# Reschedule of the layer-0 row-maximum score jobs across the two auxiliary PSUM banks

A Trainium2 kernel in raw Bass, reviewed for correctness before it was run.

## The reference

~~~python
import numpy as np
import jax
import jax.numpy as jnp
def _softmax(x, axis=-1):
    return jax.nn.softmax(x, axis=axis)
def _gelu(x):
    return jax.nn.gelu(x, approximate=True)
def _silu(x):
    return jax.nn.silu(x)
def _sigmoid(x):
    return jax.nn.sigmoid(x)
def _layernorm(x, axis=-1, eps=1e-5):
    m = jnp.mean(x, axis=axis, keepdims=True)
    v = jnp.var(x, axis=axis, keepdims=True)
    return (x - m) / jnp.sqrt(v + eps)
def _scatter_add(tgt, idx, src, axis=0):
    return tgt.at[idx].add(src)
def _segment_sum(src, seg, n):
    return jax.ops.segment_sum(src, seg, n)
kernel_name = 'mk_conv_seq_d2_conv_nchw256_95fe4f'
def setup_inputs(seed: int = 0):
    np.random.seed(seed)
    _w = jnp.asarray
    def _rec_inputs():
        import jax
        import jax.numpy as jnp
        _gk = jax.random.key(seed)
        x = -0.0002928 + 1 * jax.random.normal(jax.random.fold_in(_gk, 1), (4, 256, 64, 64), jnp.float32)
        return x
    x = _rec_inputs()
    def _L0_conv_setup():
        import jax, jax.numpy as jnp
        import numpy as np
        B, C, H, W = (4, 256, 64, 64)
        CQK = C // 8
        key = jax.random.key(seed)
        ks = jax.random.split(key, 4)
        scale = 0.02
        x = jax.random.normal(ks[0], (B, C, H, W), dtype=jnp.float32)
        Wq = jax.random.normal(ks[1], (CQK, C), dtype=jnp.float32) * scale
        bq = jnp.zeros((CQK,), dtype=jnp.float32)
        Wk = jax.random.normal(ks[2], (CQK, C), dtype=jnp.float32) * scale
        bk = jnp.zeros((CQK,), dtype=jnp.float32)
        Wv = jax.random.normal(ks[3], (C, C), dtype=jnp.float32) * scale
        bv = jnp.zeros((C,), dtype=jnp.float32)
        gamma = jnp.ones((1,), dtype=jnp.float32)
        return {'x': x, 'Wq': Wq, 'bq': bq, 'Wk': Wk, 'bk': bk, 'Wv': Wv, 'bv': bv, 'gamma': gamma}
    _L0_conv_all = _L0_conv_setup()
    _L0_conv_in = {k: v for k, v in _L0_conv_all.items() if k in ('Wq', 'bq', 'Wk', 'bk', 'Wv', 'bv', 'gamma', )}
    del _L0_conv_all
    def _L1_conv_setup():
        import jax, jax.numpy as jnp
        import numpy as np
        B, C, H, W = (8, 256, 64, 64)
        def conv1x1(x, w, b):
            return jnp.einsum('oc,nchw->nohw', w, x) + b[None, :, None, None]
        def maxpool2(x):
            return jax.lax.reduce_window(x, -jnp.inf, jax.lax.max, (1, 1, 2, 2), (1, 1, 2, 2), 'VALID')
        key = jax.random.key(seed)
        ks = jax.random.split(key, 10)
        d = C // 8
        dv = C // 2
        s = 0.05
        return {'x': jax.random.normal(ks[0], (B, C, H, W), jnp.float32), 'theta_w': jax.random.normal(ks[1], (d, C), jnp.float32) * s, 'theta_b': jax.random.normal(ks[2], (d,), jnp.float32) * s, 'phi_w': jax.random.normal(ks[3], (d, C), jnp.float32) * s, 'phi_b': jax.random.normal(ks[4], (d,), jnp.float32) * s, 'g_w': jax.random.normal(ks[5], (dv, C), jnp.float32) * s, 'g_b': jax.random.normal(ks[6], (dv,), jnp.float32) * s, 'out_w': jax.random.normal(ks[7], (C, dv), jnp.float32) * s, 'out_b': jax.random.normal(ks[8], (C,), jnp.float32) * s, 'gamma': jnp.array([0.3], jnp.float32)}
    _L1_conv_all = _L1_conv_setup()
    _L1_conv_in = {k: v for k, v in _L1_conv_all.items() if k in ('theta_w', 'theta_b', 'phi_w', 'phi_b', 'g_w', 'g_b', 'out_w', 'out_b', 'gamma', )}
    del _L1_conv_all
    return {
        "x": x,
        "L0_conv_Wq": _L0_conv_in["Wq"],
        "L0_conv_bq": _L0_conv_in["bq"],
        "L0_conv_Wk": _L0_conv_in["Wk"],
        "L0_conv_bk": _L0_conv_in["bk"],
        "L0_conv_Wv": _L0_conv_in["Wv"],
        "L0_conv_bv": _L0_conv_in["bv"],
        "L0_conv_gamma": _L0_conv_in["gamma"],
        "L1_conv_theta_w": _L1_conv_in["theta_w"],
        "L1_conv_theta_b": _L1_conv_in["theta_b"],
        "L1_conv_phi_w": _L1_conv_in["phi_w"],
        "L1_conv_phi_b": _L1_conv_in["phi_b"],
        "L1_conv_g_w": _L1_conv_in["g_w"],
        "L1_conv_g_b": _L1_conv_in["g_b"],
        "L1_conv_out_w": _L1_conv_in["out_w"],
        "L1_conv_out_b": _L1_conv_in["out_b"],
        "L1_conv_gamma": _L1_conv_in["gamma"],
    }
def reference(x, L0_conv_Wq, L0_conv_bq, L0_conv_Wk, L0_conv_bk, L0_conv_Wv, L0_conv_bv, L0_conv_gamma, L1_conv_theta_w, L1_conv_theta_b, L1_conv_phi_w, L1_conv_phi_b, L1_conv_g_w, L1_conv_g_b, L1_conv_out_w, L1_conv_out_b, L1_conv_gamma):
    import jax
    import jax.numpy as jnp
    def _L0_conv_ref(x, Wq, bq, Wk, bk, Wv, bv, gamma):
        import jax, jax.numpy as jnp
        import numpy as np
        B, C, H, W = (4, 256, 64, 64)
        CQK = C // 8
        b, c, h, w = x.shape
        n = h * w
        xf = x.reshape(b, c, n)
        q = jnp.einsum('oc,bcn->bon', Wq, xf) + bq[:, None]
        k = jnp.einsum('oc,bcn->bon', Wk, xf) + bk[:, None]
        v = jnp.einsum('oc,bcn->bon', Wv, xf) + bv[:, None]
        scores = jnp.einsum('bci,bcj->bij', q, k)
        attn = jax.nn.softmax(scores, axis=1)
        out = gamma * jnp.einsum('bcn,bnm->bcm', v, attn) + xf
        return out.reshape(b, c, h, w)
    def _L1_conv_ref(x, theta_w, theta_b, phi_w, phi_b, g_w, g_b, out_w, out_b, gamma):
        import jax, jax.numpy as jnp
        import numpy as np
        B, C, H, W = (8, 256, 64, 64)
        def conv1x1(x, w, b):
            return jnp.einsum('oc,nchw->nohw', w, x) + b[None, :, None, None]
        def maxpool2(x):
            return jax.lax.reduce_window(x, -jnp.inf, jax.lax.max, (1, 1, 2, 2), (1, 1, 2, 2), 'VALID')
        n, c, h, w = x.shape
        N, M = (h * w, h // 2 * (w // 2))
        theta = conv1x1(x, theta_w, theta_b).reshape(n, c // 8, N).transpose(0, 2, 1)
        phi = maxpool2(conv1x1(x, phi_w, phi_b)).reshape(n, c // 8, M)
        energy = jnp.einsum('nid,ndj->nij', theta, phi)
        attention = jax.nn.softmax(energy, axis=-1)
        g = maxpool2(conv1x1(x, g_w, g_b)).reshape(n, c // 2, M)
        out = jnp.einsum('ncj,nij->nci', g, attention)
        out = out.reshape(n, c // 2, h, w)
        out = conv1x1(out, out_w, out_b)
        return gamma * out + x
    def _gn(v, G=32, eps=1e-5):
        B_, C_, H_, W_ = v.shape
        g = v.reshape(B_, G, C_ // G, H_, W_)
        m = jnp.mean(g, axis=(2, 3, 4), keepdims=True)
        s = jnp.var(g, axis=(2, 3, 4), keepdims=True)
        return ((g - m) / jnp.sqrt(s + eps)).reshape(v.shape)
    def _ln_c(v, eps=1e-6):
        m = jnp.mean(v, axis=1, keepdims=True)
        s = jnp.var(v, axis=1, keepdims=True)
        return (v - m) / jnp.sqrt(s + eps)
    def _ln_t(v, eps=1e-5):
        m = jnp.mean(v, axis=-1, keepdims=True)
        s = jnp.var(v, axis=-1, keepdims=True)
        return (v - m) / jnp.sqrt(s + eps)
    def _to_tokens(v):
        B_, C_, H_, W_ = v.shape
        return v.reshape(B_, C_, H_ * W_).transpose(0, 2, 1)
    def _from_tokens(t, like):
        B_, C_, H_, W_ = like.shape
        return t.transpose(0, 2, 1).reshape(B_, C_, H_, W_)
    x = _L0_conv_ref(x, L0_conv_Wq, L0_conv_bq, L0_conv_Wk, L0_conv_bk, L0_conv_Wv, L0_conv_bv, L0_conv_gamma)
    x = _L1_conv_ref(x, L1_conv_theta_w, L1_conv_theta_b, L1_conv_phi_w, L1_conv_phi_b, L1_conv_g_w, L1_conv_g_b, L1_conv_out_w, L1_conv_out_b, L1_conv_gamma)
    return x
_drawn_inputs = setup_inputs
def setup_inputs(seed=0):
    import zlib
    import numpy as np
    out = dict(_drawn_inputs(seed))
    spreads = {'L0_conv_bq': (0.0, 0.8), 'L0_conv_bk': (0.0, 0.8), 'L0_conv_bv': (0.0, 0.1)}
    factors = {'L0_conv_Wq': 4.597,
     'L0_conv_Wk': 4.713,
     'L0_conv_Wv': 4.238,
     'L1_conv_theta_b': 8.0,
     'L1_conv_phi_b': 8.0,
     'L1_conv_g_b': 6.535,
     'L1_conv_out_b': 3.998}
    for name, (base, spread) in spreads.items():
        noise = np.random.default_rng([zlib.crc32(name.encode()), seed]).standard_normal(out[name].shape)
        drawn = base * np.exp(spread * noise) if base else spread * noise
        out[name] = jnp.asarray(drawn.astype(out[name].dtype))
    for name, factor in factors.items():
        out[name] = (out[name] * factor).astype(out[name].dtype)
    return out
~~~

## The kernel before

This version passed the check below.

Parts that the change does not touch are left out, as marked.

~~~python
from collections import namedtuple
from contextlib import ExitStack
import concourse.bass as bass
from concourse import mybir
B, C, N = 4, 256, 4096
P = 128
DK = C // 8
DV = C // 2
CT = C // P
R3 = 3 * DK
CH = 512
NCH = N // CH
SUBS = CH // P
IMG_W = 64
PW = IMG_W // 2
KT = (N // P, N // 4 // P)
KC = (N // CH, N // 4 // CH)
VT = (CT, 1)
WCOLS = 2 * P + C + DV
W_KQ, W_V, W_G = (0, P), 2 * P, 2 * P + C
COL_KQ, COL_BV, COL_BG, COL_BO, COL_G0, COL_G1 = (0, 1), 2, 4, 5, 7, 8
NCOLS = 9
PHASE = NCH * KT[0], NCH * KT[1]
IMAGE = sum(PHASE)
TILES = B * IMAGE
RING = 4
SRING = 3
AHEAD, SPLIT_AHEAD, SUM_AHEAD = 3, 2, 2
QSLOTS = 12
ASLOTS, PSLOTS = 4, 2
X0, X1, Y, S0, S1, S2, O0, A = range(8)
Job = namedtuple("Job", "name l b c k")
Entry = namedtuple("Entry", "place job")
def tile_no(l, b, n, t=0):
    return b * IMAGE + l * PHASE[0] + n * KT[l] + t
def tile_at(g):
    b, r = divmod(g, IMAGE)
    l = int(r >= PHASE[0])
    n, t = divmod(r - l * PHASE[0], KT[l])
    return l, b, n, t
def chunk_no(l, b, n):
    return (2 * b + l) * NCH + n
def chunk_before(l, b, n):
    k = chunk_no(l, b, n) - 1
    return (k // NCH % 2, k // (2 * NCH), k % NCH) if k >= 0 else None
def wide(l, b, n):
    return l == 0 and n < NCH - 1
def gated(l, b):
    return l == 1 or b == 0
def begin_step(h, ahead):
    l, b, _, _ = tile_at(h)
    return max(h - ahead, tile_no(l, b, 0) if gated(l, b) else 0)
def begun_at(g, ahead):
    return [h for h in range(g, min(g + ahead + 1, TILES)) if begin_step(h, ahead) == g]
def make_plan():
    before, during, bank = {}, {}, {}
    def on(job, at):
        bank[job] = at
        return job
    def maxima(l, b, n, kc, sub, at):
        return on(Job("ST", l, b, n, kc * SUBS + sub), at)
    def project0(b, c, banks):
        k, v0, v1 = banks
        return (on(Job("K0", 0, b, c, 0), k), Job("K0L", 0, b, c, 0),
                on(Job("V0", 0, b, c, 0), v0), Job("V0L", 0, b, c, 0),
                on(Job("V0", 0, b, c, 1), v1), Job("V0L", 0, b, c, 1))
    def rounding(l, b, c):
        return [Job("X", l, b, c, 0)] + [Job("XL", l, b, c, k) for k in range(CT)]
    def put(g, place, *jobs):
        for job in jobs:
            during.setdefault(g, []).append(Entry(place, job))
    turn = [X1, Y, S0, S1, S2]
    st_turn = [X0, O0, A]
    begin = [*rounding(0, 0, 0), *rounding(0, 0, 1)]
    for c in range(NCH):
        k, kl, v0, vl0, v1, vl1 = project0(0, c, [turn[(3 * c + i) % len(turn)] for i in range(3)])
        st = [maxima(0, 0, 0, c - 1, s, st_turn[(4 * c + s) % 3]) for s in range(SUBS)] if c else []
        begin += st[:2] + [k, v0, kl] + st[2:] + [vl0, v1, vl1]
        if c + 2 < NCH:
            begin += rounding(0, 0, c + 2)
    begin += [maxima(0, 0, 0, NCH - 1, s, (X0, O0, A, X1)[s]) for s in range(SUBS)]
    begin.append(on(Job("M", 0, 0, 0, 0), X0))
    before[0] = begin
    for b in range(B):
        more = b + 1 < B
        for n in range(NCH):
            g = tile_no(0, b, n)
            prev = chunk_before(0, b, n)
            if prev is not None:
                if wide(*prev):
                    for k in range(SUBS):
                        put(g + 1 + k, 1, Job("R", *prev, k))
                    put(g + 1 + SUBS, 1, Job("D2", *prev, 0))
                else:
                    put(g, 1, on(Job("D2", *prev, 0), X1))
                if prev[0] == 0:
                    c, h = prev[2], g + 1 + SUBS
                    put(h + 1, 1, Job("N", *prev, 0))
                    put(h + 3, 1, Job("N", *prev, 1))
                    put(h + 5, 1, Job("X", 1, b, c, 0))
                    put(h + 6, 1, Job("XL", 1, b, c, 0))
                    put(h + 8, 1, Job("XL", 1, b, c, 1))
                    put(h + 10, 1, on(Job("K1", 1, b, c, 0), X1))
                    put(h + 11, 1, Job("K1K", 1, b, c, 0), Job("K1Q", 1, b, c, 0))
                    put(h + 12, 1, Job("K1M", 1, b, c, 0), Job("K1L", 1, b, c, 0))
                    put(h + 13, 3, on(Job("G1", 1, b, c, 0), X1))
                    put(h + 15, 1, on(Job("T1", 1, b, c, 0), X1))
                    put(h + 16, 1, Job("T1L", 1, b, c, 0))
                else:
                    for k in range(CT):
                        put(g + 3 + 2 * k, 1, on(Job("Z", *prev, k), X1))
                        put(g + 3 + 1 + 2 * k, 1, Job("ZA", *prev, k))
            put(g + 22, 1, Job("XB", 0, b, n, 0))
            if n + 1 < NCH:
                steps = sorted(([(t, 3 if t else 1, X0) for t in range(25)]
                         + [(t, 1, X1) for t in (8, 11, 14, 22, 23, 24, 25)]), key=lambda e: e[:2])
                for i, (t, place, at) in enumerate(steps):
                    put(g + t, place, maxima(0, b, n + 1, i // SUBS, i % SUBS, at))
                put(g + 27, 1, Job("M", 0, b, n + 1, 0))
            else:
                for i, (t, place, at) in enumerate([(t, 3, X0) for t in range(28)]):
                    put(g + t, place, maxima(1, b, i // SUBS, 0, i % SUBS, at))
                if more:
                    for c in range(2):
                        put(g + 20 + 5 * c, 1, Job("X", 0, b + 1, c, 0))
                        put(g + 21 + 5 * c, 1, Job("XL", 0, b + 1, c, 0))
                        put(g + 23 + 5 * c, 1, Job("XL", 0, b + 1, c, 1))
            if wide(0, b, n):
                put(g + KT[0] - SUM_AHEAD, 3, Job("PL", 0, b, n, 0))
            if wide(0, b, n):
                put(g + KT[0], 1, on(Job("D1", 0, b, n, 0), X1))
            else:
                put(g + KT[0] - 1, 2, on(Job("D1", 0, b, n, 0), X1))
        last, c = (0, b, NCH - 1), NCH - 1
        d2 = on(Job("D2", *last, 0), X0)
        k1, g1 = on(Job("K1", 1, b, c, 0), X0), on(Job("G1", 1, b, c, 0), S0)
        t1 = on(Job("T1", 1, b, c, 0), S0)
        st = [maxima(1, b, 0, 1, s, (X1, Y, S1, S2)[s]) for s in range(SUBS)]
        m0 = on(Job("M", 1, b, 0, 0), X1)
        add = [Job("N", *last, k) for k in range(CT)]
        rnd = rounding(1, b, c)
        k1k, k1q, k1m, k1l = (Job(name, 1, b, c, 0) for name in ("K1K", "K1Q", "K1M", "K1L"))
        t1l = Job("T1L", 1, b, c, 0)
        if more:
            k0, k0l, v00, v00l, v01, v01l = project0(b + 1, 0, (S1, Y, S0))
            k1_, k1_l, v10, v10l, v11, v11l = project0(b + 1, 1, (S2, X1, S1))
            k2, k2l, v20, v20l, v21, v21l = project0(b + 1, 2, (O0, Y, X1))
            before[tile_no(1, b, 0)] = [
                d2, k0, v00, *add, v01, *rnd, k0l, v00l, v01l, k1_, v10, k1_l, v10l, v11, v11l,
                k1, *rounding(0, b + 1, 2), k1k, g1, k1m, t1, *rounding(0, b + 1, 3), *st, k2, v20, m0,
                k1q, k1l, t1l, k2l, v20l]
        else:
            before[tile_no(1, b, 0)] = [d2, *add, *rnd, k1, k1k, g1, k1m, t1, *st, m0, k1q, k1l, t1l]
        for n in range(NCH):
            g = tile_no(1, b, n)
            if n:
                prev = (1, b, n - 1)
                put(g, 1, on(Job("D2", *prev, 0), X0))
                for k in range(CT):
                    put(g + 2 + 2 * k, 3, on(Job("Z", *prev, k), X0))
                    put(g + 2 + 1 + 2 * k, 3, Job("ZA", *prev, k))
                if n + 1 < NCH:
                    put(g, 1, Job("M", 1, b, n + 1, 0))
                if n in (4, 5):
                    for i in range(2):
                        put(g + 5 + i, 1, maxima(1, b, NCH - 1, 0, 2 * (n - 4) + i, X1))
            else:
                for s in range(SUBS):
                    put(g + s, 3, maxima(1, b, 1, 1, s, X0))
                put(g + 5, 1, Job("M", 1, b, 1, 0))
            put(g + KT[1] - 1, 2, on(Job("D1", 1, b, n, 0), X0))
            if n + 2 < NCH:
                for s, (t, place) in enumerate(((4, 3), (5, 3), (6, 3), (7, 3))):
                    put(g + t, place, maxima(1, b, n + 2, 1, s, Y))
            if more:
                if n < NCH - 1:
                    for s, (t, place, at) in enumerate(((2, 3, Y), (3, 3, Y), (5, 3, X0), (6, 3, X0))):
                        put(g + t, place, maxima(0, b + 1, 0, n, s, at))
                if n == NCH - 2:
                    for s in range(SUBS):
                        put(g + 4 + s, 3, maxima(0, b + 1, 0, NCH - 1, s, Y))
                if n == NCH - 1:
                    put(g, 1, Job("M", 0, b + 1, 0, 0))
        if more:
            g = tile_no(1, b, 0)
            put(g, 1, v21)
            put(g + 1, 1, v21l)
            k_at = {3: 2, 4: 8 + 3, 5: 16 + 4, 6: 32 + 1, 7: 40 + 1}
            v_at = {3: (5, 8), 4: (8 + 6, 16 + 1), 5: (24, 24 + 3),
                    6: (PHASE[1] + 8, PHASE[1] + 11), 7: (PHASE[1] + 14, PHASE[1] + 17)}
            for c in range(3, NCH):
                k, kl, v0, vl0, v1, vl1 = project0(b + 1, c, (X1, X1, X1))
                put(g + k_at[c], 3, k)
                put(g + k_at[c] + 2, 1, kl)
                put(g + v_at[c][0], 3, v0)
                put(g + v_at[c][0] + 2, 1, vl0)
                put(g + v_at[c][1], 3, v1)
                put(g + v_at[c][1] + 2, 1, vl1)
            for c, t in ((4, 4), (5, 8 + 4), (6, 16 + 5), (7, 24 + 6)):
                put(g + t, 1, Job("X", 0, b + 1, c, 0))
                put(g + t, 3, Job("XL", 0, b + 1, c, 0))
                put(g + t + 2, 1, Job("XL", 0, b + 1, c, 1))
    tail = (1, B - 1, NCH - 1)
    end = [on(Job("D2", *tail, 0), X0)]
    end += [on(Job("Z", *tail, k), (X0, X1)[k]) for k in range(CT)] + [Job("ZA", *tail, k) for k in range(CT)]
    for entries in during.values():
        entries.sort(key=lambda e: e.place)
    return before, during, end, bank
BEFORE, DURING, END, BANK = make_plan()
def job_order():
    for g in range(TILES):
        for job in BEFORE.get(g, ()):
            yield job
        for entry in DURING.get(g, ()):
            yield entry.job
    for job in END:
        yield job
USE, USES = {}, [0] * 8
ROUND, HIGH = {}, {}
LAST_READ = []
ROW_OF = {}
for _job in job_order():
    if _job in BANK:
        USE[_job] = USES[BANK[_job]]
        USES[BANK[_job]] += 1
    if _job.name == "X":
        ROUND[_job] = len(ROUND)
        LAST_READ.append(Job("G1", 1, _job.b, _job.c, 0) if _job.l else Job("V0", 0, _job.b, _job.c, 1))
    if _job.name in ("M", "D2") and _job not in BANK and not (_job.name == "D2" and wide(*_job[1:4])):
        ROW_OF[_job] = sum(j.name == _job.name for j in ROW_OF)
    if _job.name in ("K0", "V0", "K1Q", "K1K", "T1"):
        HIGH[_job] = len(HIGH)
LAST_MAX, LAST_ON_Y, LAST_ON = {}, {}, {}
for _job in job_order():
    if _job.name == "ST":
        LAST_MAX[_job[1:4]] = _job
    if BANK.get(_job) == Y:
        LAST_ON_Y[_job.b + 1 if _job.l else _job.b] = _job
for _g, _jobs in BEFORE.items():
    for _job in _jobs:
        if _job in BANK and BANK[_job] >= S0:
            LAST_ON[_g, BANK[_job]] = _job
def build(nc, x_d, w_d, wo_d, cols_d, y_d):
    f32, f32r = mybir.dt.float32, mybir.dt.float32r
    ALU, ACT, AX = mybir.AluOpType, mybir.ActivationFunctionType, mybir.AxisListType
    x_v = x_d.rearrange("b (t p) n -> p (b t) n", p=P)
    y_v = y_d.rearrange("b (t p) n -> p (b t) n", p=P)
    w_v = w_d.rearrange("(t p) m -> p t m", p=P)
    spill_v = nc.dram_tensor("spill", [B, C, N], f32, kind="Internal").ap().rearrange("b (t p) n -> p (b t) n", p=P)
    ctx = ExitStack()
    with ctx:
        def sb(name, shape, dt=f32):
            return ctx.enter_context(nc.sbuf_tensor(name, shape, dt))
        def pb(name):
            return ctx.enter_context(nc.psum_tensor(name, [P, CH], f32))
        def sem(name):
            return ctx.enter_context(nc.semaphore(name))
        xa = [sb(f"xa{i}", [P, CT, CH]) for i in range(ASLOTS)]
        xp = [sb(f"xp{i}", [P, CT, CH]) for i in range(PSLOTS)]
        keys = (sb("keys0", [P, KT[0] * P], f32r), sb("keys1", [P, KT[1] * P], f32r))
        queries = sb("queries", [P, QSLOTS, CH], f32r)
        vh = (sb("vh0", [P, KT[0], C], f32r), sb("vh1", [P, KT[1], DV], f32r))
        vl = (sb("vl0", [P, KT[0], C], f32r), sb("vl1", [P, KT[1], DV], f32r))
        prob = sb("prob", [P, RING, CH])
        prob_h = sb("prob_h", [P, RING, CH], f32r)
        prob_l = sb("prob_l", [P, RING, CH], f32r)
        xh = [sb(f"xh{i}", [P, CT, CH], f32r) for i in range(2)]
        xl = [sb(f"xl{i}", [P, CT, CH], f32r) for i in range(2)]
        w_sb = prob[:, :, :].rearrange("p i c -> p (i c)")[:, 0:CT * WCOLS].rearrange("p (t m) -> p t m", t=CT)
        wh = sb("wh", [P, CT, WCOLS], f32r)
        wl = sb("wl", [P, CT, WCOLS], f32r)
        wo = sb("wo", [DV, C])
        cols = sb("cols", [P, NCOLS])
        gbv = sb("gbv", [P, CT])
        cb = sb("cb", [P, CT])
        ident = sb("ident", [P, P])
        ident_r = sb("ident_r", [P, P], f32r)
        ones = sb("ones", [P, 1])
        mx0 = sb("mx0", [P, SUBS, KC[0]])
        mx1 = sb("mx1", [P, NCH, SUBS, KC[1]])
        nm_wide = sb("nm_wide", [P, SUBS, R3 + 2], f32r)
        nm_cols, nm_turned = sb("nm_cols", [P, DK], f32r), sb("nm_turned", [P, DK])
        psums, psums_l = sb("psums", [P, CH], f32r), sb("psums_l", [P, CH], f32r)
        ones_r = sb("ones_r", [P, P], f32r)
        rsum = sb("rsum", [P, SUBS])
        osb = sb("osb", [P, CT, CH])
        zc = sb("zc", [P, CT, CH])
        gpool = sb("gpool", [P, P])
        ppool = sb("ppool", [2 * DK, P])
        s_ps = [pb(f"s_ps{i}") for i in range(SRING)]
        o_ps = [pb(f"o_ps{i}") for i in range(2)]
        acc = pb("acc")
        aux = (pb("aux0"), pb("aux1"), o_ps[1], *s_ps, o_ps[0], acc)
        w_in, cols_in = sem("w_in"), sem("cols_in")
        xa_in = [sem(f"xa_in{i}") for i in range(ASLOTS)]
        xa_out = [sem(f"xa_out{i}") for i in range(ASLOTS)]
        xp_in = [sem(f"xp_in{i}") for i in range(PSLOTS)]
        pool_setup, dve_setup, act_setup, pe_setup = (
            sem("pool_setup"), sem("dve_setup"), sem("act_setup"), sem("pe_setup"))
        s_full, p_ready, ph_ready, pl_ready = sem("s_full"), sem("p_ready"), sem("ph_ready"), sem("pl_ready")
        av_done, acc_done = sem("av_done"), sem("acc_done")
        full = [sem(f"full{i}") for i in range(len(aux))]
        free = [sem(f"free{i}") for i in range(len(aux))]
        xh_ready, xl_ready, high_ready = sem("xh_ready"), sem("xl_ready"), sem("high_ready")
        xb_ready, x1_ready, y_ready = sem("xb_ready"), sem("x1_ready"), sem("y_ready")
        ppool_ready, key1_ready = sem("ppool_ready"), sem("key1_ready")
        mx_chain, rsum_ready, normed = sem("mx_chain"), sem("rsum_ready"), sem("normed")
        nm_turn, nm_in = sem("nm_turn"), sem("nm_in")
        low_sums, inverted = sem("low_sums"), sem("inverted")
        psums_ready, o_act, o_dve = sem("psums_ready"), sem("o_act"), sem("o_dve")
        def chunk(n):
            return slice(n * CH, (n + 1) * CH)
        def q_slot(l, b, n):
            return chunk_no(l, b, n) % QSLOTS
        def image0(b, n):
            return b * NCH + n
# ... lines 317 to 334 left out
        KQ_K, KQ_Q, NM = slice(0, 2 * DK), slice(2 * DK, R3), slice(R3, R3 + 2)
        Q_PAD = slice(2 * DK, P)
# ... lines 337 to 444 left out
        def _(act):
# ... lines 446 to 464 left out
            def copy_o(l, b, n):
                act.wait_ge(av_done, tile_no(l, b, n, KT[l] - 1) + 1)
                prev = chunk_before(l, b, n)
                if prev is not None:
                    if prev[0] == 0:
                        act.wait_ge(x1_ready, CT * image0(*prev[1:]) + CT)
# ... lines 471 to 473 left out
            def copy_acc(l, b, n):
                prev = chunk_before(l, b, n)
                if prev is not None:
                    wait_full(act, Job("D1", *prev, 0))
                act.wait_ge(acc_done, tile_no(l, b, n, KT[l] - 1) + 1)
                if not wide(l, b, n):
                    wait(act, y_ready, CT * (image0(b, n) - 1) + 1 if l and n else CT * NCH * b)
                nc.scalar.activation(psums[:, :] if wide(l, b, n) else zc[:, 0, :], acc[:, :],
# ... lines 482 to 555 left out
        def _(dve):
# ... lines 557 to 566 left out
            dve.wait_ge(pe_setup, 1)
            nc.vector.tensor_tensor(out=cb[:, :], in0=cols[:, COL_BO:COL_BO + CT], in1=aux[X0][:, 0:CT],
                                    op=ALU.add).then_inc(dve_setup, 1)
            dve.wait_ge(dve_setup, 3)
            nc.vector.tensor_scalar(cb[:, :], cb[:, :], cols[:, COL_G1:COL_G1 + 1], None,
                                    ALU.mult).then_inc(dve_setup, 1)
            def add_prob(h):
# ... lines 574 to 576 left out
                if t == 0:
                    wait(dve, psums_ready, chunk_no(l, b, n))
                    prev = chunk_before(l, b, n)
                    if prev is not None and wide(*prev):
                        dve.wait_ge(low_sums, prev[1] * (NCH - 1) + prev[2] + 1)
                    if (h, A) in LAST_ON:
# ... lines 583 to 590 left out
            def copy_o(b, n):
                dve.wait_ge(av_done, tile_no(0, b, n, KT[0] - 1) + 1)
                prev = chunk_before(0, b, n)
                if prev is not None:
                    if prev[0] == 0:
                        dve.wait_ge(x1_ready, CT * image0(*prev[1:]) + CT)
# ... lines 597 to 613 left out
            def maximum(job):
# ... lines 615 to 633 left out
                nc.vector.tensor_tensor(out=lo, in0=nm, in1=hi.bitcast(f32), op=ALU.subtract).then_inc(free[BANK[job]], 1)
                if rows not in BANK:
                    dve.wait_ge(free[BANK[job]], USE[job] + 1)
                    wait(dve, nm_in, 16 * SUBS * ROW_OF[rows])
                    nc.vector.transpose(out=nm_turned[:, :], in_=nm_cols[:, :].bitcast(f32)).then_inc(nm_turn, 1)
            def entry(job):
# ... lines 640 to 647 left out
                elif name == "PL":
                    dve.wait_ge(psums_ready, chunk_no(l, b, c) + 1)
                    nc.vector.tensor_tensor(out=psums_l[:, :], in0=acc[:, :], in1=psums[:, :].bitcast(f32),
                                            op=ALU.subtract).then_inc(low_sums, 1)
                elif name == "D1" and not wide(l, b, c):
                    wait_full(dve, job)
                    nc.vector.reciprocal(rsum[:, :], bank[:, 0:SUBS]).then_inc(free[BANK[job]], 1)
# ... lines 655 to 727 left out
            for g in range(TILES):
                l, b, n, t = tile_at(g)
                prev = chunk_before(l, b, n)
                if t == 0 and prev is not None and prev[0] == 0:
                    copy_o(*prev[1:])
                for job in BEFORE.get(g, ()):
                    entry(job)
                fresh = t == KT[l] - SUM_AHEAD
                if not fresh:
                    for h in begun_at(g, SUM_AHEAD):
                        add_prob(h)
# ... lines 739 to 746 left out
        def _(pe):
            mm = nc.tensor.matmul
            pe.wait_ge(cols_in, 32)
            for ct in range(CT):
                last = mm(aux[X0][:, ct:ct + 1], wo[:, ct * P:(ct + 1) * P], cols[:, COL_BG:COL_BG + 1],
                          start=True, stop=True)
            last.then_inc(pe_setup, 1)
# ... lines 754 to 769 left out
            def attend(h, ct):
                l, b, n, t = tile_at(h)
                if ct == 0:
                    if t == 0:
                        prev = chunk_before(l, b, n)
                        if prev is not None:
                            pe.wait_ge(o_act, chunk_no(l, b, n))
                            if prev[0] == 0:
# ... lines 778 to 804 left out
            def entry(job):
                if job not in BANK:
                    return
                name, l, b, c, k = job
# ... lines 809 to 865 left out
            for g in range(TILES):
# ... lines 867 to 875 left out
                for h in begun_at(g, AHEAD):
                    if not (fresh and h == g + SRING):
                        scores(h)
                entries_at(1)
# ... lines 880 to 888 left out
def kernel(x, L0_conv_Wq, L0_conv_bq, L0_conv_Wk, L0_conv_bk, L0_conv_Wv, L0_conv_bv, L0_conv_gamma,
# ... lines 890 to 917 left out
    ins = [nc.dram_tensor(k, a.shape, f32, kind="ExternalInput").ap() for k, a in arrays.items()]
    y = nc.dram_tensor("y", (B, C, N), f32, kind="ExternalOutput").ap()
# ... lines 920 to 923 left out
~~~

## The change

While each layer-0 chunk but the last of an image is attended, the 32 "ST" jobs that find the row maxima for the next query chunk run in the gaps of the tile loop on the auxiliary banks `X0` and `X1`. The change thins the jobs on `X0`, leaving out tiles 3 and 6 and adding tile 25. One more job goes to `X1`, at tile 18, between the key/query projection and the value projection of the next layer. The count stays at 32, and the maxima are still complete before the "M" job at tile 27.

~~~diff
--- before.py
+++ after.py
@@ -111,10 +111,10 @@
                         put(g + 3 + 2 * k, 1, on(Job("Z", *prev, k), X1))
                         put(g + 3 + 1 + 2 * k, 1, Job("ZA", *prev, k))
             put(g + 22, 1, Job("XB", 0, b, n, 0))
             if n + 1 < NCH:
-                steps = sorted(([(t, 3 if t else 1, X0) for t in range(25)]
-                         + [(t, 1, X1) for t in (8, 11, 14, 22, 23, 24, 25)]), key=lambda e: e[:2])
+                steps = sorted([(t, 3 if t else 1, X0) for t in range(26) if t not in (3, 6)]
+                               + [(t, 1, X1) for t in (8, 11, 14, 18, 22, 23, 24, 25)], key=lambda e: e[:2])
                 for i, (t, place, at) in enumerate(steps):
                     put(g + t, place, maxima(0, b, n + 1, i // SUBS, i % SUBS, at))
                 put(g + 27, 1, Job("M", 0, b, n + 1, 0))
             else:
~~~

## The check

The check is the build for the chip, then a run in the instruction-level simulator with its race detector on. The run must end, and the outputs must be finite and agree with the reference within bounds. The ways it can end:

A. it passes
B. a data race: two accesses to the same memory (SBUF, PSUM or DRAM) that nothing orders, a PSUM bank conflict among them
C. a semaphore race: a wait that different increments can meet, or an increment or clear that is not ordered with a wait and can change what the wait sees
D. deadlock or hang: instructions wait on each other for ever, whether the build finds the cycle, the simulator stops, or the run times out
E. NaN or inf turns up in an output or on the way
F. wrong values: finite, but they differ from the reference by more than the check allows
G. a read of memory that was never written or still holds another tile's data, or an access out of bounds
H. the build refuses the kernel: no space, an operand or instruction that the hardware rules do not allow, or a check of the builder such as low-precision accumulation
I. the chip stops the program with an error

## The review, before the run

**Count and order.** The old list had 25 + 7 = 32 entries. The new one has 24 on `X0` (`range(26)` without 3 and 6) and 8 on `X1`, again 32 = `KC[0] * SUBS`. `i // SUBS` therefore still runs 0..7, and every column of `mx0` is written. The sort by `(t, place)` agrees with the later sort by place, so `USE`, `LAST_MAX` and program order come from one sequence. The last maximum is now at t=25 place 3, still before "M" at t=27. No index, shape or dtype changes.

**Bank X0.** In these tiles `X0` carries only ST jobs, at most one per tile. t=24 followed by t=25 is the same pattern as the earlier consecutive tiles. Safe.

**Bank X1, n ≥ 1.** With `h = g + 5`, K1 is at t=15, K1K/K1Q at 16, K1M/K1L at 17, G1 at 18 place 3, T1 at 20 and T1L at 21. The new ST at t=18 place 1 falls after K1L and before G1. Every reader of K1 precedes it in each engine's order. The jobs at 22 to 25 follow T1L. Safe.

**Bank X1, n = 0, b = 0.** There is no previous chunk, and the first image's projections are all in `before[0]`. Safe.

**Bank X1, n = 0, b ≥ 1.** This place deserves the least trust. The projections of image b+1 are spread from `g = tile_no(1, b, 0)`, and some run past `PHASE[1]` = 64 into layer 0 of the next image. `v_at` holds `6: (PHASE[1] + 8, PHASE[1] + 11), 7: (PHASE[1] + 14, PHASE[1] + 17)`, all on `(X1, X1, X1)`. In the new image's tiles:

- V0 runs at t = 8, 11, 14 and 17, place 3.
- V0L runs two tiles later, at t = 10, 13, 16 and 19, place 1.

The old X1 maxima at 8, 11 and 14, place 1, each came just before a V0 and after the preceding V0L. The next was at 22. The new one at 18 falls between V0 (17) and V0L (19).

V0L forms the low part, the fp32 bank minus its rounded high part, as the visible "PL" job does with `acc` and `psums`. So `X1` cannot be free until V0L has read it. By the Trainium skill's PSUM page GpSimd cannot read PSUM. By its ScalarE page an activation adds only a scale, a bias and an `alpha` to its one input tensor. The tensor subtraction therefore belongs to VectorE. The row maximum is on VectorE too (`def maximum(job)` in the `dve` block).

For b=1, n=0 (`IMAGE` = 320):

1. Tile 337: PE writes V0 (chunk 7, half 1) to X1 as use u.
2. Tile 338, place 1: PE reaches ST with i=19 (kc=4, sub=3), use u+1. It must wait until `free[X1]` reaches u+1, which V0L supplies.
3. Tile 338: DVE takes entries in tile order, so it reaches the same ST and waits until `full[X1]` reaches u+2, which PE supplies after its ST.
4. Tile 339: V0L, which would raise `free[X1]`, stands behind that wait in DVE's in-order program.

PE waits for DVE's later instruction, and DVE waits for PE's blocked one. ACT can finish V0's high part but cannot release the bank. PE's remaining `scores` and `attend` also stop, so every engine stalls. Escape would need DVE to run V0L ahead of the tile-338 entry. The visible loop `for g in range(TILES)` with per-tile entries gives no such path, although the lines that walk `DURING` are left out.

**Races.** Use counts are monotonic and come from the same job order, so the wait holds PE back rather than letting it overwrite V0. The fault is a cycle, not an overwrite.

**Numerics.** A maximum does not depend on the order of its parts. Nothing else changes.

Chances: A 4%, B 2%, C 1%, D 90%, E 0.5%, F 1%, G 0.5%, H 0.5%, I 0.5%.

Forecast: D

## The result

The version deadlocked.

~~~text
DeadlockException: Deadlock detected!
simulate(): machine quiescent with 7 timeline(s) still parked — deadlock:
  core 0 I-16574: parked on SemWait { wait: SyncWait { sync_type: semaphore, id: 123, ant_name: Some("full1"), wait_mode: sem_ge_imm, wait_value: Some(121), wait_reg: None }, receive_overhead_ns: 7 }
  core 0 I-16576: parked on DeviceAcquire { device: Engine { engine: DVE, component: WAIT_STAGE }, role: OTHER, parts: DeviceParts { mask: 65535, mode: 0 } }
  core 0 I-16578: parked on DeviceAcquire { device: Engine { engine: DVE, component: WAIT_STAGE }, role: OTHER, parts: DeviceParts { mask: 65535, mode: 0 } }
  core 0 I-1863: parked on SemWait { wait: SyncWait { sync_type: semaphore, id: 118, ant_name: Some("ph_ready"), wait_mode: sem_ge_imm, wait_value: Some(343), wait_reg: None }, receive_overhead_ns: 8 }
  core 0 I-206: parked on SemWait { wait: SyncWait { sync_type: semaphore, id: 149, ant_name: Some("nm_turn"), wait_mode: sem_ge_imm, wait_value: Some(16), wait_reg: None }, receive_overhead_ns: 0 }
  core 0 I-28386: parked on SemWait { wait: SyncWait { sync_type: semaphore, id: 131, ant_name: Some("free1"), wait_mode: sem_ge_imm, wait_value: Some(120), wait_reg: None }, receive_overhead_ns: 12 }
  core 0 I-7633: parked on SemWait { wait: SyncWait { sync_type: semaphore, id: 116, ant_name: Some("s_full"), wait_mode: sem_ge_imm, wait_value: Some(343), wait_reg: None }, receive_overhead_ns: 4 }
  Core 0: PE waits for ACT, ACT waits for PE.
  Core 0: PE is stuck at I-28386 (EventSemaphore, just before kernel.py:822): free1 (Sem131) is 119 and must be >= 120. ACT I-9815 (Activation, kernel.py:536) would add 1, but comes 1130 instructions after I-7633, where ACT is stuck; 311 more instructions would add to it.
  Core 0: ACT is stuck at I-7633 (EventSemaphore, just before kernel.py:462): s_full (Sem116) is 342 and must be >= 343. PE I-28402 (Matmult, kernel.py:766) would add 1, but comes 11 instructions after I-28386, where PE is stuck; 937 more instructions would add to it.
  Core 0: PL is stuck at I-1863 (EventSemaphore, just before kernel.py:409): ph_ready (Sem118) is 342 and must be >= 343. ACT I-7636 (Activation, kernel.py:464) would add 1, but comes 2 instructions after I-7633, where ACT is stuck; 937 more instructions would add to it.
  Core 0: DVE is stuck at I-16574 (TensorReduce, kernel.py:620): full1 (Sem123) is 120 and must be >= 121. PE I-28387 (Matmult, kernel.py:822) would add 1, but comes 1 instruction after I-28386, where PE is stuck; 310 more instructions would add to it.
[cut]
~~~

## The repair

A later version passed the same check. Against the failing version:

~~~diff
--- before.py
+++ after.py
@@ -107,19 +107,19 @@
                     put(h + 15, 1, on(Job("T1", 1, b, c, 0), X1))
                     put(h + 16, 1, Job("T1L", 1, b, c, 0))
                 else:
                     for k in range(CT):
                         put(g + 3 + 2 * k, 1, on(Job("Z", *prev, k), X1))
                         put(g + 3 + 1 + 2 * k, 1, Job("ZA", *prev, k))
             put(g + 22, 1, Job("XB", 0, b, n, 0))
             if n + 1 < NCH:
                 steps = sorted([(t, 3 if t else 1, X0) for t in range(26) if t not in (3, 6)]
-                               + [(t, 1, X1) for t in (8, 11, 14, 18, 22, 23, 24, 25)], key=lambda e: e[:2])
+                               + [(t, 1, X1) for t in (8, 11, 14, 18 if n else 17, 22, 23, 24, 25)], key=lambda e: e[:2])
                 for i, (t, place, at) in enumerate(steps):
                     put(g + t, place, maxima(0, b, n + 1, i // SUBS, i % SUBS, at))
                 put(g + 27, 1, Job("M", 0, b, n + 1, 0))
             else:
                 for i, (t, place, at) in enumerate([(t, 3, X0) for t in range(28)]):
                     put(g + t, place, maxima(1, b, i // SUBS, 0, i % SUBS, at))
                 if more:
                     for c in range(2):
                         put(g + 20 + 5 * c, 1, Job("X", 0, b + 1, c, 0))
~~~

## Why

The fault is the new entry 18 in `[(t, 1, X1) for t in (8, 11, 14, 18, 22, 23, 24, 25)]`, on the trips with n = 0 and b ≥ 1. On those trips the last value projections of the image share bank `X1`. Those of chunk 7 come from `7: (PHASE[1] + 14, PHASE[1] + 17)`, and each V0L is put two tiles after its V0.

An image has 8·32 + 8·8 = 320 tiles, so b = 1, n = 0 starts at tile 320. Code order on `X1` is then:

- tile 337, place 3: V0 (chunk 7, half 1);
- tile 338, place 1: the new ST;
- tile 339, place 1: V0L of that V0.

The use numbers of `X1` (`aux` index 1, hence "full1" and "free1") up to that V0 are:

- `before[0]`: 5 projections + 1 maximum = 6.
- Layer 0 of image 0: 9 for n = 0, 12 for each of n = 1..6, 4 for n = 7, which is 85.
- Start of layer 1: one maximum, M, v10 and v21 = 4.
- Layer 1: 4 maxima at n = 4 and 5.
- Projections of chunks 3 to 7 before this V0: 14.
- Tiles 320 to 336: D2, two Z, and the maxima at 8, 11 and 14 = 6.

The sum is 119, so this V0 is use 119 and the ST is use 120. The ST on PE needs `free1` ≥ 120, and its reduction on DVE needs `full1` ≥ 121. Those are the two values in the report. `full1` at 120 shows V0 written, and `free1` at 119 shows it not released.

In PE's program the ST at 338 waits for the release of V0. In DVE's program the reduction of that ST (a TensorReduce) precedes V0L, which would release the bank. DVE waits for PE's matmul I-28387, one instruction behind PE's wait, and PE waits for something behind DVE's wait.

Two other values fit the same tile, if `s_full` counts one score per tile. `s_full` is 342, so scores 0 to 341 are done; `scores(341)` is issued at step 338 before `entries_at(1)`. `nm_turn` ≥ 16 is also awaited. Fifteen unbanked M jobs come earlier, and the sixteenth is M for (0, 1, 1) at tile 347.

The line "PE waits for ACT, ACT waits for PE" goes with a PE line that names only one of 312 instructions that would raise `free1`. That ACT instruction lies 1130 instructions further on. ACT and Pool are held by the scores that PE no longer issues.

The repair is `18 if n else 17`. At tile 337, place 1, the ST follows V0L of chunk 7, half 0 (tile 336) and precedes V0 at place 3. It takes use 119 and V0 takes use 120, so neither waits on a later job. This removes the cycle and does not merely quiet the check. For n ≥ 1 the entry stays at 18, after K1L at 17 and before G1 at 18, place 3. The condition also moves the entry for b = 0, where 18 did no harm: the run went through all of image 0.

The rest of the change, the 24 `X0` entries of `range(26)` without 3 and 6, stays in the repaired version and has no part in the fault.

The evidence does not show the body of V0L. That it runs on DVE and raises `free1` is inferred from its likely form, a subtraction out of PSUM, from the count, and from the report, where the ACT instruction named as raising `free1` lies 1130 instructions further on. Whether 17 would serve for every n is not run.

## On a chip

Yes, the program would hang on a chip: the DVE queue is strict FIFO, PE keeps its matmuls in program order, and neither of the two semaphore waits can be met. The Trainium skill's page "Debugging Trainium Hangs" gives unsatisfiable dependencies or semaphore waits as a cause of kernel hangs, which end in an execution timeout. The cycle itself rests on the code and the report; no run on a chip is shown.

## The review in hindsight

The review forecast D and placed the fault correctly. The deciding step was to follow the projections that cross the image boundary: "The new one at 18 falls between V0 (17) and V0L (19)." From there it gave PE's and DVE's code order at tiles 337 to 339, and saw that what each engine waits for stood behind the other's wait.

It left the use number as "u". Counting the jobs on `X1` gives 119, and so the exact waits of 120 and 121 before any run.

One small gap: for n = 0 and b ≥ 1 it did not walk the D2 or the Z jobs (for b = 1 at tile 320 and at 323 and 325), which also use `X1`. They stand as in the version that passed, and each ZA comes one tile after its Z and before the first maximum at 328.

## What to carry to other kernels

When a job is moved within a schedule over shared PSUM banks, list every user of that bank in the tile window, including jobs scheduled by another phase whose offsets run past its end. For each user write down the tile that fills the bank and the tile that releases it. A new fill must not fall between the two if one in-order engine serves both the new job and the release and reaches the new job before the release. Do this for the first trip of each image separately, because its neighbours differ from those of the steady state.
